# Engine ordering in the attention pipeline and PSUM access ordering and accumulation flags in the expert pipeline

A Trainium2 kernel in raw Bass, reviewed for correctness before it was run.

## The reference

~~~python
import numpy as np
import jax
import jax.numpy as jnp
def _softmax(x, axis=-1):
    return jax.nn.softmax(x, axis=axis)
def _gelu(x):
    return jax.nn.gelu(x, approximate=True)
def _silu(x):
    return jax.nn.silu(x)
def _sigmoid(x):
    return jax.nn.sigmoid(x)
def _layernorm(x, axis=-1, eps=1e-05):
    m = jnp.mean(x, axis=axis, keepdims=True)
    v = jnp.var(x, axis=axis, keepdims=True)
    return (x - m) / jnp.sqrt(v + eps)
def _scatter_add(tgt, idx, src, axis=0):
    return tgt.at[idx].add(src)
def _segment_sum(src, seg, n):
    return jax.ops.segment_sum(src, seg, n)
kernel_name = 'mk_lm_tower_d1_tok_ids768_r4_5d4cfe'
def setup_inputs(seed: int=0):
    np.random.seed(seed)
    _w = jnp.asarray
    def _rec_inputs():
        import jax
        import jax.numpy as jnp
        _rk = jax.random.key(seed)
        x = jax.random.randint(jax.random.fold_in(_rk, 1), (16, 128), 0, 30522, jnp.int32)
        mask_BS_i1_0 = jnp.where(jnp.ones((16, 128), dtype=bool), 1, 0).astype(jnp.int32)
        pos_BS = jnp.broadcast_to(jnp.arange(128, dtype=jnp.int32), (16, 128))
        return (x, mask_BS_i1_0, pos_BS)
    x, mask_BS_i1_0, pos_BS = _rec_inputs()
    def _L0_tok_setup():
        import jax, jax.numpy as jnp
        import numpy as np
        VOCAB = 30522
        MAX_POS = 128
        TYPE_VOCAB = 2
        HIDDEN = 192
        EPS = 1e-12
        key = jax.random.key(seed)
        k1, k2, k3, k4, k5, k6, k7 = jax.random.split(key, 7)
        B, S = (64, 128)
        input_ids = jax.random.randint(k1, (B, S), 0, VOCAB, dtype=jnp.int32)
        token_type_ids = jax.random.randint(k2, (B, S), 0, TYPE_VOCAB, dtype=jnp.int32)
        position_ids = jnp.broadcast_to(jnp.arange(S, dtype=jnp.int32), (B, S))
        word_emb = jax.random.normal(k3, (VOCAB, HIDDEN), dtype=jnp.float32) * 0.02
        pos_emb = jax.random.normal(k4, (MAX_POS, HIDDEN), dtype=jnp.float32) * 0.02
        type_emb = jax.random.normal(k5, (TYPE_VOCAB, HIDDEN), dtype=jnp.float32) * 0.02
        gamma = jnp.ones((HIDDEN,), dtype=jnp.float32) + 0.01 * jax.random.normal(k6, (HIDDEN,), dtype=jnp.float32)
        beta = 0.01 * jax.random.normal(k7, (HIDDEN,), dtype=jnp.float32)
        return {'input_ids': input_ids, 'token_type_ids': token_type_ids, 'position_ids': position_ids, 'word_emb': word_emb, 'pos_emb': pos_emb, 'type_emb': type_emb, 'gamma': gamma, 'beta': beta}
    _L0_tok_all = _L0_tok_setup()
    _L0_tok_in = {k: v for k, v in _L0_tok_all.items() if k in ('word_emb', 'pos_emb', 'type_emb', 'gamma', 'beta')}
    del _L0_tok_all
    def _L0_attn_setup():
        import jax, jax.numpy as jnp
        import numpy as np
        import math
        H = 12
        LOGIT_SCALE_MAX = math.log(1.0 / 0.01)
        def _normalize(t, eps=1e-12):
            n = jnp.linalg.norm(t, axis=-1, keepdims=True)
            return t / jnp.maximum(n, eps)
        key = jax.random.key(seed)
        ks = jax.random.split(key, 4)
        L, N, C = (256, 8, 192)
        scale = (C // H) ** (-0.5)
        return {'x': jax.random.normal(ks[0], (L, N, C), jnp.float32), 'in_proj_weight': jax.random.normal(ks[1], (3 * C, C), jnp.float32) * scale, 'in_proj_bias': jnp.zeros((3 * C,), jnp.float32), 'logit_scale': jnp.full((H, 1, 1), jnp.log(10.0), jnp.float32), 'head_scale': jnp.ones((H, 1, 1), jnp.float32), 'out_w': jax.random.normal(ks[2], (C, C), jnp.float32) * scale, 'out_b': jnp.zeros((C,), jnp.float32)}
    _L0_attn_all = _L0_attn_setup()
    _L0_attn_in = {k: v for k, v in _L0_attn_all.items() if k in ('in_proj_weight', 'in_proj_bias', 'logit_scale', 'head_scale', 'out_w', 'out_b')}
    del _L0_attn_all
    def _L0_ffn_setup():
        import jax, jax.numpy as jnp
        import numpy as np
        import math
        B, T, C = (8, 512, 192)
        E = 3
        HD = C // E
        TOPK = 2
        NGLOB = 4
        def _masked_softmax(att, mask):
            att = jnp.where(mask, -jnp.inf, att)
            return jax.nn.softmax(att, axis=-1)
        key = jax.random.key(seed)
        ks = jax.random.split(key, 16)
        s = 0.02
        return {'x': jax.random.normal(ks[0], (B, T, C), jnp.float32), 'Wqk': jax.random.normal(ks[1], (C, 2 * C), jnp.float32) * s, 'bqk': jnp.zeros((2 * C,), jnp.float32), 'Wv': jax.random.normal(ks[2], (E, C, HD), jnp.float32) * s, 'bv': jnp.zeros((E, HD), jnp.float32), 'conv_w': jax.random.normal(ks[3], (HD, 1, 3), jnp.float32) * s, 'conv_b': jnp.zeros((HD,), jnp.float32), 'glob': jax.random.normal(ks[4], (NGLOB, HD), jnp.float32) * 0.02, 'pos_bias': jnp.zeros((64, 64), jnp.float32), 'Wg1': jax.random.normal(ks[5], (C, 32), jnp.float32) * s, 'bg1': jnp.zeros((32,), jnp.float32), 'Wg2': jax.random.normal(ks[6], (32, E), jnp.float32) * s, 'bg2': jnp.zeros((E,), jnp.float32), 'Wp': jax.random.normal(ks[7], (C, C), jnp.float32) * s, 'bp': jnp.zeros((C,), jnp.float32)}
    _L0_ffn_all = _L0_ffn_setup()
    _L0_ffn_in = {k: v for k, v in _L0_ffn_all.items() if k in ('Wqk', 'bqk', 'Wv', 'bv', 'conv_w', 'conv_b', 'glob', 'pos_bias', 'Wg1', 'bg1', 'Wg2', 'bg2', 'Wp', 'bp')}
    del _L0_ffn_all
    return {'x': x, 'mask_BS_i1_0': mask_BS_i1_0, 'pos_BS': pos_BS, 'L0_tok_word_emb': _L0_tok_in['word_emb'], 'L0_tok_pos_emb': _L0_tok_in['pos_emb'], 'L0_tok_type_emb': _L0_tok_in['type_emb'], 'L0_tok_gamma': _L0_tok_in['gamma'], 'L0_tok_beta': _L0_tok_in['beta'], 'L0_attn_in_proj_weight': _L0_attn_in['in_proj_weight'], 'L0_attn_in_proj_bias': _L0_attn_in['in_proj_bias'], 'L0_attn_logit_scale': _L0_attn_in['logit_scale'], 'L0_attn_head_scale': _L0_attn_in['head_scale'], 'L0_attn_out_w': _L0_attn_in['out_w'], 'L0_attn_out_b': _L0_attn_in['out_b'], 'L0_ffn_Wqk': _L0_ffn_in['Wqk'], 'L0_ffn_bqk': _L0_ffn_in['bqk'], 'L0_ffn_Wv': _L0_ffn_in['Wv'], 'L0_ffn_bv': _L0_ffn_in['bv'], 'L0_ffn_conv_w': _L0_ffn_in['conv_w'], 'L0_ffn_conv_b': _L0_ffn_in['conv_b'], 'L0_ffn_glob': _L0_ffn_in['glob'], 'L0_ffn_pos_bias': _L0_ffn_in['pos_bias'], 'L0_ffn_Wg1': _L0_ffn_in['Wg1'], 'L0_ffn_bg1': _L0_ffn_in['bg1'], 'L0_ffn_Wg2': _L0_ffn_in['Wg2'], 'L0_ffn_bg2': _L0_ffn_in['bg2'], 'L0_ffn_Wp': _L0_ffn_in['Wp'], 'L0_ffn_bp': _L0_ffn_in['bp']}
def reference(x, mask_BS_i1_0, pos_BS, L0_tok_word_emb, L0_tok_pos_emb, L0_tok_type_emb, L0_tok_gamma, L0_tok_beta, L0_attn_in_proj_weight, L0_attn_in_proj_bias, L0_attn_logit_scale, L0_attn_head_scale, L0_attn_out_w, L0_attn_out_b, L0_ffn_Wqk, L0_ffn_bqk, L0_ffn_Wv, L0_ffn_bv, L0_ffn_conv_w, L0_ffn_conv_b, L0_ffn_glob, L0_ffn_pos_bias, L0_ffn_Wg1, L0_ffn_bg1, L0_ffn_Wg2, L0_ffn_bg2, L0_ffn_Wp, L0_ffn_bp):
    import jax
    import jax.numpy as jnp
    def _L0_tok_ref(input_ids, token_type_ids, position_ids, word_emb, pos_emb, type_emb, gamma, beta):
        import jax, jax.numpy as jnp
        import numpy as np
        VOCAB = 30522
        MAX_POS = 128
        TYPE_VOCAB = 2
        HIDDEN = 192
        EPS = 1e-12
        x = word_emb[input_ids] + type_emb[token_type_ids] + pos_emb[position_ids]
        mean = jnp.mean(x, axis=-1, keepdims=True)
        var = jnp.mean(jnp.square(x - mean), axis=-1, keepdims=True)
        y = (x - mean) * jax.lax.rsqrt(var + EPS)
        return y * gamma + beta
    def _L0_attn_ref(x, in_proj_weight, in_proj_bias, logit_scale, head_scale, out_w, out_b):
        import jax, jax.numpy as jnp
        import numpy as np
        import math
        H = 12
        LOGIT_SCALE_MAX = math.log(1.0 / 0.01)
        def _normalize(t, eps=1e-12):
            n = jnp.linalg.norm(t, axis=-1, keepdims=True)
            return t / jnp.maximum(n, eps)
        L, N, C = x.shape
        D = C // H
        qkv = x @ in_proj_weight.T + in_proj_bias
        q, k, v = jnp.split(qkv, 3, axis=-1)
        def to_heads(t):
            return t.reshape(L, N, H, D).transpose(1, 2, 0, 3)
        q, k, v = (to_heads(q), to_heads(k), to_heads(v))
        attn = jnp.einsum('nhld,nhmd->nhlm', _normalize(q), _normalize(k))
        ls = jnp.exp(jnp.minimum(logit_scale, LOGIT_SCALE_MAX))
        attn = attn * ls[None]
        attn = jax.nn.softmax(attn, axis=-1)
        o = jnp.einsum('nhlm,nhmd->nhld', attn, v)
        o = o * head_scale[None]
        o = o.transpose(2, 0, 1, 3).reshape(L, N, C)
        return o @ out_w.T + out_b
    def _L0_ffn_ref(x, Wqk, bqk, Wv, bv, conv_w, conv_b, glob, pos_bias, Wg1, bg1, Wg2, bg2, Wp, bp):
        import jax, jax.numpy as jnp
        import numpy as np
        import math
        B, T, C = (8, 512, 192)
        E = 3
        HD = C // E
        TOPK = 2
        NGLOB = 4
        def _masked_softmax(att, mask):
            att = jnp.where(mask, -jnp.inf, att)
            return jax.nn.softmax(att, axis=-1)
        Bx, Tx, Cx = x.shape
        scale = 1.0 / math.sqrt(HD)
        gate = jax.nn.softmax(jax.nn.relu(x @ Wg1 + bg1) @ Wg2 + bg2, axis=-1)
        top_w, top_i = jax.lax.top_k(gate, TOPK)
        top_w = jax.nn.softmax(top_w, axis=-1)
        qk = x @ Wqk + bqk
        q, k = (qk[..., :Cx], qk[..., Cx:])
        q = q.reshape(Bx, Tx, E, HD)
        k = k.reshape(Bx, Tx, E, HD)
        rows = jnp.arange(Tx)[:, None]
        ys = []
        for e in range(E):
            qe = q[:, :, e]
            ke = k[:, :, e]
            ve = x @ Wv[e] + bv[e]
            if e == 0:
                qc = jnp.transpose(qe, (0, 2, 1))
                qc = jax.lax.conv_general_dilated(qc, conv_w, window_strides=(1,), padding=((1, 1),), feature_group_count=HD, dimension_numbers=('NCH', 'OIH', 'NCH'))
                qe = jnp.transpose(qc + conv_b[None, :, None], (0, 2, 1))
            elif e == 1:
                gb = jnp.broadcast_to(glob[None], (Bx, NGLOB, HD))
                ke = jnp.concatenate([ke, gb], axis=1)
                ve = jnp.concatenate([ve, gb], axis=1)
            att = jnp.einsum('btd,bsd->bts', qe, ke) * scale
            if e == 2 and Tx <= 64:
                att = att + pos_bias[:Tx, :Tx][None]
            S = att.shape[-1]
            mask = jnp.arange(S)[None, :] > rows
            att = _masked_softmax(att, mask[None])
            ys.append(jnp.einsum('bts,bsd->btd', att, ve))
        ys = jnp.stack(ys, axis=2)
        w_e = jnp.sum(jax.nn.one_hot(top_i, E, dtype=x.dtype) * top_w[..., None], axis=-2)
        combined = (ys * w_e[..., None]).reshape(Bx, Tx, Cx)
        return combined @ Wp + bp
    h = _L0_tok_ref(x, mask_BS_i1_0, pos_BS, L0_tok_word_emb, L0_tok_pos_emb, L0_tok_type_emb, L0_tok_gamma, L0_tok_beta)
    h = h + _L0_attn_ref(_layernorm(h, axis=-1), L0_attn_in_proj_weight, L0_attn_in_proj_bias, L0_attn_logit_scale, L0_attn_head_scale, L0_attn_out_w, L0_attn_out_b)
    h = h + _L0_ffn_ref(_layernorm(h, axis=-1), L0_ffn_Wqk, L0_ffn_bqk, L0_ffn_Wv, L0_ffn_bv, L0_ffn_conv_w, L0_ffn_conv_b, L0_ffn_glob, L0_ffn_pos_bias, L0_ffn_Wg1, L0_ffn_bg1, L0_ffn_Wg2, L0_ffn_bg2, L0_ffn_Wp, L0_ffn_bp)
    return h
_drawn_inputs = setup_inputs
def setup_inputs(seed=0):
    import zlib
    import numpy as np
    out = dict(_drawn_inputs(seed))
    spreads = {'L0_attn_in_proj_bias': (0.0, 0.1),
     'L0_attn_logit_scale': (2.3025851249694824, 0.2),
     'L0_attn_head_scale': (1.0, 0.2),
     'L0_attn_out_b': (0.0, 0.8),
     'L0_ffn_bqk': (0.0, 0.8),
     'L0_ffn_bv': (0.0, 0.8),
     'L0_ffn_conv_b': (0.0, 0.8),
     'L0_ffn_pos_bias': (0.0, 0.1),
     'L0_ffn_bg1': (0.0, 0.8),
     'L0_ffn_bg2': (0.0, 0.8),
     'L0_ffn_bp': (0.0, 0.787)}
    factors = {'L0_tok_gamma': 4.691,
     'L0_tok_beta': 3.835,
     'L0_ffn_Wqk': 8.0,
     'L0_ffn_Wv': 8.0,
     'L0_ffn_conv_w': 8.0,
     'L0_ffn_Wg1': 8.0,
     'L0_ffn_Wg2': 8.0,
     'L0_ffn_Wp': 8.0}
    for name, (base, spread) in spreads.items():
        noise = np.random.default_rng([zlib.crc32(name.encode()), seed]).standard_normal(out[name].shape)
        drawn = base * np.exp(spread * noise) if base else spread * noise
        out[name] = jnp.asarray(drawn.astype(out[name].dtype))
    for name, factor in factors.items():
        out[name] = (out[name] * factor).astype(out[name].dtype)
    return out
~~~

## The kernel before

This version deadlocked:

~~~text
DeadlockException: Deadlock detected!
simulate(): machine quiescent with 38 timeline(s) still parked — deadlock:
  core 0 I-1242: parked on SemWait { wait: SyncWait { sync_type: semaphore, id: 126, ant_name: Some("squares_done"), wait_mode: sem_ge_imm, wait_value: Some(3), wait_reg: None }, receive_overhead_ns: 7 }
  core 0 I-1244: parked on DeviceAcquire { device: Engine { engine: DVE, component: WAIT_STAGE }, role: OTHER, parts: DeviceParts { mask: 65535, mode: 0 } }
  core 0 I-1246: parked on DeviceAcquire { device: Engine { engine: DVE, component: WAIT_STAGE }, role: OTHER, parts: DeviceParts { mask: 65535, mode: 0 } }
  core 0 I-1248: parked on DeviceAcquire { device: Engine { engine: DVE, component: WAIT_STAGE }, role: OTHER, parts: DeviceParts { mask: 65535, mode: 0 } }
  core 0 I-1250: parked on DeviceAcquire { device: Engine { engine: DVE, component: WAIT_STAGE }, role: OTHER, parts: DeviceParts { mask: 65535, mode: 0 } }
  core 0 I-1252: parked on DeviceAcquire { device: Engine { engine: DVE, component: WAIT_STAGE }, role: OTHER, parts: DeviceParts { mask: 65535, mode: 0 } }
  core 0 I-1254: parked on DeviceAcquire { device: Engine { engine: DVE, component: WAIT_STAGE }, role: OTHER, parts: DeviceParts { mask: 65535, mode: 0 } }
  core 0 I-2321: parked on DeviceAcquire { device: Engine { engine: PE, component: WAIT_STAGE }, role: OTHER, parts: DeviceParts { mask: 65535, mode: 0 } }
[cut]
~~~

Parts that the change does not touch are left out, as marked.

~~~python
from contextlib import ExitStack
import concourse.bass as bass
from concourse import mybir
ALU = mybir.AluOpType
ACT = mybir.ActivationFunctionType
AX = mybir.AxisListType
F32 = mybir.dt.float32
F32R = mybir.dt.float32r
F16 = mybir.dt.float16
BF16 = mybir.dt.bfloat16
I32 = mybir.dt.int32
U32 = mybir.dt.uint32
P = 128
LOG_SCALE_MAX = 4.605170185988092
MASK_Q, MASK_K = 128.0, 64.0
KEY_SCALE = 16.0
CAUSAL_OFF = -1.0e30
def block_kernel(nc, word_ids, type_ids, pos_ids, word_emb, pos_emb, type_emb, gamma, beta,
                 w_in, b_in, logit_scale, head_scale, w_out, b_out,
                 w_qk, b_qk, w_v, b_v, conv_w, conv_b, w_g1, b_g1, w_g2, b_g2, w_p, b_p,
                 h_scratch, out):
    C = word_emb.shape[1]
    T = word_ids.shape[1]
    H = logit_scale.shape[0]
    D = C // H
    L = out.shape[0]
    NPOS = P // L
    E = b_g2.shape[0]
    HD = C // E
    G1 = b_g1.shape[0]
    CB = C - P
    NG = 3
    J = H // 2
    U = L // 2
    NQKV = 3 * C
    NW2 = 3 * C + G1
    DA = D + 1
    ctx = ExitStack()
    with ctx:
        def sb(name, shape, dt=F32):
            return ctx.enter_context(nc.sbuf_tensor(name, shape, dt))
        def pb(name, shape, dt=F32):
            return ctx.enter_context(nc.psum_tensor(name, shape, dt))
        def sem(name):
            return ctx.enter_context(nc.semaphore(name))
# ... lines 46 to 60 left out
        ident_h = sb("ident_h", [P, P], F16)
        ident_b = sb("ident_b", [P, P], BF16)
        minus_half = sb("minus_half", [P, 2 * H])
        eps = sb("eps", [P, 3])
# ... lines 65 to 81 left out
        mm_lhs = sb("mm_lhs", [P, J, P], F16)
        causal = sb("causal", [P, 4, P], BF16)
        conv_c = sb("conv_c", [HD, 4])
        wg2_b = sb("wg2_b", [P, E, G1])
# ... lines 86 to 217 left out
        q_qk = sem("p_qk_done")
        q_vg = sem("p_vg_done")
        q_qe = sem("p_qk_copied")
        q_cv = sem("p_conv")
        q_rl = sem("p_relu")
        q_vc = sem("p_v_copied")
        q_gp = sem("p_gate_pool")
# ... lines 225 to 245 left out
        pV = psB
        pS = psS
        pP = [psC, psD]
        block = ctx.enter_context(nc.Block())
# ... lines 250 to 252 left out
        def steps(eng, stages, n, last):
# ... lines 254 to 259 left out
            with eng.Fori(lo, hi - 1, 2) as s:
                for k in range(2):
                    stages(s + k, (lo + k) % 2, lambda off: True)
            for s in range(hi, n + last):
                one(s)
# ... lines 265 to 312 left out
        def _(pool):
            pool.iota(iota_p[:], pattern=[[0, 1]], base=0, channel_multiplier=1,
                      allow_small_or_imprecise_dtypes=True).then_inc(s_pc, 1)
            pool.memset(minus_half[:], -0.5).then_inc(s_pc, 1)
            pool.memset(ident[:], 0.0).then_inc(s_pc, 1)
# ... lines 318 to 328 left out
            pool.tensor_copy(ident_h[:], ident[:]).then_inc(s_pc, 1)
            pool.tensor_copy(ident_b[:], ident[:]).then_inc(s_pc, 1)
            pool.memset(own_pos[:], 1.0).then_inc(s_pc, 1)
            pool.wait_ge(s_pc, 7)
# ... lines 333 to 374 left out
            pool.tensor_tensor(mm_lhs[:], mm_sel[:], mm_sum[:].unsqueeze(1).broadcast_to([P, J, P]), ALU.add).then_inc(s_pc, 1)
            pool.memset(causal[:], 0.0).then_inc(s_pc, 1)
            pool.wait_ge(s_pc, c0 + 13)
            pool.affine_select(out=causal[:], in_=causal[:], compare_op=ALU.is_ge, fill=CAUSAL_OFF, base=0,
                               pattern=[[0, 4], [-1, P]], channel_multiplier=1).then_inc(s_pc, 1)
            def rstd(ve, rs, mv, eps, s_in, v_in, s_own, t):
# ... lines 381 to 413 left out
            def gate(u, b):
                wait(pool, q_rl, u + 1)
                pool.tensor_tensor(p_rw[b][:], p_rl[b][:].unsqueeze(2).broadcast_to([P, 2, E, G1]),
                                   wg2_b[:].unsqueeze(1).broadcast_to([P, 2, E, G1]), ALU.mult).then_inc(q_gp, 1)
# ... lines 418 to 428 left out
        def _(act):
# ... lines 430 to 512 left out
            def p_hi(u, b):
                wait(act, q_xT, u + 1)
                wait(act, q_vg, u - 1)
                act.activation(p_xh[b][:].rearrange("p a n -> p (a n)"), pX[:], ACT.Copy).then_inc(q_hi, 1)
            def p_qkcopy(u, b):
# ... lines 518 to 522 left out
            def p_relu(u, b):
                wait(act, q_vg, u + 1)
                wait(act, q_gp, u - 1)
                vg = pV[:, 0:2 * (C + G1)].rearrange("p (a n) -> p a n", a=2)
                act.activation(p_rl[b][:], vg[:, :, C:C + G1], ACT.Relu).then_inc(q_rl, 1)
            def p_gate(u, b):
                wait(act, q_gd, 7 * u + 3)
# ... lines 530 to 559 left out
        def _(dve):
# ... lines 561 to 568 left out
            dve.tensor_scalar(lscale_min[:], lscale[:], LOG_SCALE_MAX, None, ALU.min).then_inc(s_cd, 1)
            dve.memset(qk_scale[:, H:2 * H], KEY_SCALE).then_inc(s_cd, 1)
            dve.wait_ge(s_tabs, 64)
            dve.tensor_tensor(type_diff[:], type_tab[:, 1, :], type_tab[:, 0, :], ALU.subtract).then_inc(s_cd, 1)
            dve.tensor_tensor(pos_tab0[:], pos_tab[:], type_tab[:, 0, :], ALU.add).then_inc(s_cd, 1)
            dve.tensor_copy(type_f[:], ids_t[:]).then_inc(s_cd, 1)
            for b in range(2):
                for tile in (xn[b], oa[b]):
                    dve.memset(tile[:, C:C + 1], 1.0)
                    dve.memset(tile[:, C + 1:2 * P], 0.0)
                for tile in (p_xn[b], p_y[b]):
                    dve.memset(tile[:, :, C:C + 1], 1.0)
                    dve.memset(tile[:, :, C + 1:2 * P], 0.0)
                dve.memset(vaug[b][:, :, D:DA], 1.0)
                dve.memset(p_v[b][:, :, HD:HD + 1], 1.0).then_inc(s_cd, 1)
            dve.wait_ge(s_cs, 3)
            dve.tensor_tensor(wi_lo[:], wi_f[:], wi_hi[:].bitcast(F32), ALU.subtract).then_inc(s_cd, 1)
            dve.wait_ge(s_wop, 16 * 8)
            for c in range(2):
                dve.tensor_scalar(wo_s[:, c, :], wo_f[:, c, :], hs_col[:, c:c + 1], None, ALU.mult).then_inc(s_cd, 1)
            dve.wait_ge(s_cs, 4)
            dve.tensor_tensor(w2_lo[:], w2_f[:], w2_hi[:].bitcast(F32), ALU.subtract).then_inc(s_cd, 1)
            def build_onehot(t, b):
                wait(dve, s_pos, t - 1)
                dve.tensor_scalar(onehot[b][:], pos_row[:, bass.ts(t, P)], iota_p[:, 0:1], None, ALU.is_equal).then_inc(s_oh, 1)
            def embed(t, b):
                if isinstance(t, int) and t < 3:
                    dve.wait_ge(s_word[t], 16)
                elif isinstance(t, int) and t == 3:
                    dve.wait_ge(s_word[3], 16 * (T - 3))
                dve.scalar_tensor_tensor(emb_a[b][:], type_diff[:], type_f[:, bass.ds(t, 1)],
                                         word[:, bass.ds(t, 1), :].rearrange("p a c -> p (a c)"), ALU.mult, ALU.add).then_inc(s_e1, 1)
                wait(dve, s_e1, 4 * t + 1)
                wait(dve, s_pos, t + 1)
                dve.tensor_tensor(emb_b[b][:], emb_a[b][:], psA[:, 0:C], ALU.add).then_inc(s_e1, 1)
                wait(dve, s_e1, 4 * t + 2)
                dve.bn_stats(st1[b][:], emb_b[b][:]).then_inc(s_e1, 1)
                wait(dve, s_e1, 4 * t + 3)
                if not isinstance(t, int) or t + 1 < T:
                    build_onehot(t + 1, 1 - b)
                dve.bn_aggr(mv1[b][:], st1[b][:]).then_inc(s_e1, 1)
            def normalise(t, b):
                wait(dve, s_ln1, 2 * t + 2)
                wait(dve, s_aff, 2 * (t - 2) + 1)
                dve.tensor_scalar(nrm[b][:], emb_b[b][:], mv1[b][:, 0:1], rs1[b][:, 0:1], ALU.subtract, ALU.mult).then_inc(s_nd, 1)
            def stats2(t, b):
                wait(dve, s_aff, 2 * t + 2)
                dve.bn_stats(st2[b][:], h0[:, bass.ds(t, 1), :].rearrange("p a c -> p (a c)")).then_inc(s_nd, 1)
            def stats2_end(t, b):
                if isinstance(t, int):
                    wait(dve, s_nd, 3 * t + 2)
                dve.bn_aggr(mv2[b][:], st2[b][:]).then_inc(s_nd, 1)
            def normalise2(t, b):
                wait(dve, s_ln2, 2 * t + 2)
                wait(dve, s_xT, t - 1)
                dve.tensor_scalar(xn[b][:, 0:C], h0[:, bass.ds(t, 1), :].rearrange("p a c -> p (a c)"), mv2[b][:, 0:1], rs2[b][:, 0:1],
                                  ALU.subtract, ALU.mult).then_inc(s_xn, 1)
            def x_lo(t, b):
                wait(dve, s_hi, t + 1)
                dve.tensor_tensor(xt_lo[b][:].rearrange("p a n -> p (a n)"), psB[:, 0:2 * P],
                                  xt_hi[b][:].bitcast(F32).rearrange("p a n -> p (a n)"), ALU.subtract).then_inc(s_lo, 1)
            def square_sums(t, b):
                wait(dve, s_sq, t + 1)
                dve.tensor_reduce(ssq[b][:], sq[b][:].rearrange("p (h d) -> p h d", d=D), AX.X, ALU.add).then_inc(s_ss, 1)
                wait(dve, s_ss, 2 * t + 1)
                dve.tensor_scalar(ssc[b][:], ssq[b][:], 1e-24, None, ALU.max).then_inc(s_ss, 1)
            def units(t, b):
                wait(dve, s_rn, 2 * t + 2)
                wait(dve, s_ul, 2 * (t - 1))
                dve.tensor_tensor(unit[b][:].rearrange("p (h d) -> p h d", d=D), qk3,
                                  rnk[b][:].unsqueeze(2).broadcast_to([P, 2 * H, D]), ALU.mult).then_inc(s_unit, 1)
            def maxima(t, b, g):
                wait(dve, s_sc, 3 * t + g + 1)
                wait(dve, s_mT, t - 1)
                dst = nmx[b][:].rearrange("q (p x) -> q p x", p=2)[:, :, 2 * g:2 * g + 2]
                dve.tensor_reduce(dst, psS[:, :, 0:2 * P].rearrange("q p (j c) -> q p j c", j=2), AX.X, ALU.max,
                                  negate=True).then_inc(s_mx, 1)
            def attn_out(t, b):
                wait(dve, s_pv, 3 * t + 3)
                dve.reciprocal(rsum[b][:].unsqueeze(2), pvo[:, :, D:DA]).then_inc(s_rc, 1)
                wait(dve, s_rc, t + 1)
                wait(dve, s_oT, t - 1)
                dve.tensor_tensor(oa[b][:, 0:C].rearrange("p (h d) -> p h d", d=D), pvo[:, :, 0:D],
                                  rsum[b][:].unsqueeze(2).broadcast_to([P, H, D]), ALU.mult).then_inc(s_oa, 1)
            def residual(t, b):
                wait(dve, s_pr, t + 1)
                if not isinstance(t, int) or t >= 2:
                    wait(dve, s_st1[b], (t - b) * 8)
                dve.tensor_tensor(h1t[b][:], psA[:, 0:C], h0[:, bass.ds(t, 1), :].rearrange("p a c -> p (a c)"), ALU.add).then_inc(s_h1, 1)
            dve.wait_ge(s_pc, 29)
            dve.wait_ge(s_cs, 2)
            dve.wait_ge(s_cd, 11)
            build_onehot(0, 0)
            def stages(s, b, on):
                if on(2):
                    units(s - 2, b)
                if on(0):
                    embed(s, b)
                if on(1):
                    x_lo(s - 1, 1 - b)
                if on(0):
                    normalise(s, b)
                if on(1):
                    square_sums(s - 1, 1 - b)
                if on(2):
                    maxima(s - 2, b, 0)
                if on(0):
                    stats2(s, b)
                if on(3):
                    attn_out(s - 3, 1 - b)
                if on(2):
                    if on(0):
                        wait(dve, s_nd, 3 * s + 2)
                    maxima(s - 2, b, 1)
                if on(0):
                    stats2_end(s, b)
                    normalise2(s, b)
                if on(2):
                    maxima(s - 2, b, 2)
                if on(3):
                    residual(s - 3, 1 - b)
            steps(dve, stages, T, 3)
            def p_stats(u, b):
                if isinstance(u, int):
                    dve.wait_ge(q_h[u // 2], 16)
                for a in range(2):
                    dve.bn_stats(p_st[b][:, a, :], hb[:, bass.ds(2 * u + a, 1), :].rearrange("p a c -> p (a c)")).then_inc(q_st, 1)
            def p_stats_end(u, b):
                for a in range(2):
                    if isinstance(u, int):
                        wait(dve, q_st, 4 * u + 1 + a)
                    dve.bn_aggr(p_mv[b][:, a, :], p_st[b][:, a, :]).then_inc(q_st, 1)
            def p_norm(u, b):
                wait(dve, q_rs, 2 * u + 2)
                wait(dve, q_xT, u - 1)
                for a in range(2):
                    dve.tensor_scalar(p_xn[b][:, a, 0:C], hb[:, bass.ds(2 * u + a, 1), :].rearrange("p a c -> p (a c)"), p_mv[b][:, a, 0:1],
                                      p_rs[b][:, a:a + 1], ALU.subtract, ALU.mult).then_inc(q_xn, 1)
            def p_lo(u, b):
                wait(dve, q_hi, u + 1)
                dve.tensor_tensor(p_xl[b][:].rearrange("p a n -> p (a n)"), pX[:],
                                  p_xh[b][:].bitcast(F32).rearrange("p a n -> p (a n)"), ALU.subtract).then_inc(q_lo, 1)
            def p_vcopy(u, b):
                wait(dve, q_vg, u + 1)
                wait(dve, q_pv, u - 1)
                vg = pV[:, 0:2 * (C + G1)].rearrange("p (a n) -> p a n", a=2)
                dve.tensor_copy(p_v[b][:, :, 0:HD].rearrange("p (a e) d -> p a e d", a=2),
                                vg[:, :, 0:C].rearrange("p a (e d) -> p a e d", e=E)).then_inc(q_vc, 1)
            def p_conv(u, b):
                wait(dve, q_qe, 3 * u + 1)
                q0 = p_qk[b][0:HD, 0, :].rearrange("p (a n) -> p a n", a=2)
                c = p_cv[b]
                wait(dve, q_sc, u - 1)
                dve.tensor_scalar(c[:], q0, conv_c[:, 1:2], conv_c[:, 3:4], ALU.mult, ALU.add).then_inc(q_cv, 1)
                wait(dve, q_cv, 3 * u + 1)
                dve.scalar_tensor_tensor(c[:, :, 1:P], q0[:, :, 0:P - 1], conv_c[:, 0:1], c[:, :, 1:P], ALU.mult, ALU.add).then_inc(q_cv, 1)
                wait(dve, q_cv, 3 * u + 2)
                dve.scalar_tensor_tensor(c[:, :, 0:P - 1], q0[:, :, 1:P], conv_c[:, 2:3], c[:, :, 0:P - 1], ALU.mult, ALU.add).then_inc(q_cv, 1)
            def bc(x):
                return x.unsqueeze(2).broadcast_to([P, 2, E])
            def three(x):
                return x.rearrange("p (a e) -> p a e", e=E)
            def p_gate(u, b):
                n = 7 * u
                wait(dve, q_gp, u + 1)
                dve.tensor_reduce(p_lg[b][:], p_rw[b][:].rearrange("p a e g -> p (a e) g"), AX.X, ALU.add).then_inc(q_gd, 1)
                wait(dve, q_gd, n + 1)
                dve.tensor_tensor(three(p_lb[b][:]), three(p_lg[b][:]), bg2_b[:].unsqueeze(1).broadcast_to([P, 2, E]), ALU.add).then_inc(q_gc, 1)
                wait(dve, q_gc, 3 * u + 1)
                dve.tensor_reduce(p_gm[b][:], three(p_lb[b][:]), AX.X, ALU.max, negate=True).then_inc(q_gd, 1)
                wait(dve, q_gd, n + 2)
                dve.tensor_tensor(three(p_gd[b][:]), three(p_lb[b][:]), bc(p_gm[b][:]), ALU.add).then_inc(q_gd, 1)
            def p_gate2(u, b):
                n = 7 * u
                wait(dve, q_ga, 2 * u + 1)
                dve.tensor_reduce(p_gs[b][:], three(p_ge[b][:]), AX.X, ALU.add).then_inc(q_gd, 1)
                wait(dve, q_gd, n + 4)
                dve.reciprocal(p_gr[b][:], p_gs[b][:]).then_inc(q_gd, 1)
                wait(dve, q_gd, n + 5)
                dve.tensor_tensor(three(p_g[b][:]), three(p_ge[b][:]), bc(p_gr[b][:]), ALU.mult).then_inc(q_gd, 1)
            def p_gate3(u, b):
                g3 = three(p_g[b][:])
                wait(dve, q_gd, 7 * u + 6)
                dve.tensor_tensor(p_mn[b][:], g3[:, :, 1:3], g3[:, :, 0:2], ALU.min).then_inc(q_kp, 1)
                wait(dve, q_kp, 4 * u + 1)
                dve.tensor_tensor(p_kp[b][:, :, 0:1], g3[:, :, 0:1], p_mn[b][:, :, 1:2], ALU.is_ge).then_inc(q_kp, 1)
                dve.tensor_tensor(p_kp[b][:, :, 2:3], g3[:, :, 2:3], p_mn[b][:, :, 0:1], ALU.is_gt).then_inc(q_kp, 1)
                wait(dve, q_kp, 4 * u + 3)
                dve.tensor_tensor(p_ks[b][:].unsqueeze(2), p_kp[b][:, :, 0:1], p_kp[b][:, :, 2:3], ALU.add).then_inc(q_kp, 1)
                wait(dve, q_kp, 4 * u + 4)
                dve.tensor_scalar(p_kp[b][:, :, 1:2], p_ks[b][:].unsqueeze(2), -1.0, 2.0, ALU.mult, ALU.add).then_inc(q_gc, 1)
                wait(dve, q_gc, 3 * u + 2)
                wait(dve, q_ga, 2 * u + 2)
                dve.tensor_tensor(three(p_ek[b][:]), three(p_eg[b][:]), p_kp[b][:], ALU.mult).then_inc(q_gc, 1)
                wait(dve, q_gc, 3 * u + 3)
                dve.tensor_reduce(p_es[b][:], three(p_ek[b][:]), AX.X, ALU.add).then_inc(q_ge, 1)
                wait(dve, q_ge, 2 * u + 1)
                dve.reciprocal(p_er[b][:], p_es[b][:]).then_inc(q_ge, 1)
                wait(dve, q_ge, 2 * u + 2)
                dve.tensor_tensor(three(p_w[b][:]), three(p_ek[b][:]), bc(p_er[b][:]), ALU.mult).then_inc(q_gd, 1)
            def p_shift(u, b):
                wait(dve, q_sc, u + 1)
                s4 = pS[:, 0, :].rearrange("p (i n) -> p i n", n=P)
                s2 = pS[:, 1, 0:2 * P].rearrange("p (i n) -> p i n", n=P)
                dve.tensor_reduce(p_nm[b][:, 0:4], s4, AX.X, ALU.max, negate=True).then_inc(q_nm, 1)
                dve.tensor_reduce(p_nm[b][:, 4:6], s2, AX.X, ALU.max, negate=True).then_inc(q_nm, 1)
                wait(dve, q_nm, 2 * u + 2)
                wait(dve, q_ex, u - 1)
                dve.tensor_tensor(p_sh[b][:, 0:4, :], s4, p_nm[b][:, 0:4].unsqueeze(2).broadcast_to([P, 4, P]), ALU.add)
                dve.tensor_tensor(p_sh[b][:, 4:6, :], s2, p_nm[b][:, 4:6].unsqueeze(2).broadcast_to([P, 2, P]), ALU.add).then_inc(q_sh, 1)
            def p_outs(u, b):
                pv = pQ[:, 0, 0:2 * E * (HD + 1)].rearrange("p (i d) -> p i d", d=HD + 1)
                wait(dve, q_pv, u + 1)
                dve.reciprocal(p_ri[b][:].unsqueeze(2), pv[:, :, HD:HD + 1]).then_inc(q_fc, 1)
                wait(dve, q_fc, 2 * u + 1)
                dve.tensor_tensor(p_fc[b][:], p_ri[b][:], p_w[b][:], ALU.mult).then_inc(q_fc, 1)
                wait(dve, q_fc, 2 * u + 2)
                wait(dve, q_yT, u - 1)
                dve.tensor_tensor(p_y[b][:, :, 0:C].rearrange("p a (e d) -> p a e d", e=E),
                                  pv[:, :, 0:HD].rearrange("p (a e) d -> p a e d", a=2),
                                  p_fc[b][:].rearrange("p (a e) -> p a e", a=2).unsqueeze(3).broadcast_to([P, 2, E, HD]), ALU.mult).then_inc(q_y, 1)
            def p_residual(u, b):
                wait(dve, q_pr, u + 1)
                if not isinstance(u, int) or u >= 2:
                    wait(dve, s_out[b], (u - b) * 8)
                dve.tensor_tensor(p_o[b][:], pV[:, 0:2 * C].rearrange("p (a n) -> p a n", a=2), hb[:, bass.ds(2 * u, 2), :], ALU.add).then_inc(q_o, 1)
            def stages2(s, b, on):
                if on(0):
                    p_stats(s, b)
                if on(1):
                    if on(0):
                        wait(dve, q_st, 4 * s + 2)
                    p_shift(s - 1, 1 - b)
                if on(0):
                    p_stats_end(s, b)
                    p_norm(s, b)
                    p_lo(s, b)
                    p_conv(s, b)
                    p_vcopy(s, b)
                    p_gate(s, b)
                if on(1):
                    p_outs(s - 1, 1 - b)
                if on(0):
                    p_gate2(s, b)
# ... lines 813 to 819 left out
        def _(pe):
            pe.wait_ge(s_pc, 4)
            pe.wait_ge(s_cd, 4)
            def pos_rows(t, b):
                wait(pe, s_oh, t + 1)
                wait(pe, s_nmt, t - 2)
                wait(pe, s_h1, t - 3)
                pe.matmul(psA[:, 0:C], onehot[b][:], pos_tab0[:], start=True, stop=True).then_inc(s_pos, 1)
            def x_transpose(t, b):
                wait(pe, s_xn, t + 1)
# ... lines 830 to 856 left out
            def scores(t, b, g):
                wait(pe, s_qkt, 3 * t + g + 1)
                wait(pe, s_mx, 3 * t + g)
                for j in range(2):
                    for p in range(2):
                        r = slice(64 * p, 64 * p + 64)
                        m = pe.matmul(psS[:, p, j * P:(j + 1) * P], qkt[b][r, g, j, :], qkt[b][r, g, 2 + j, :], start=True, stop=True)
                m.then_inc(s_sc, 1)
            def max_transpose(t, b):
                wait(pe, s_mx, 3 * t + 3)
                wait(pe, s_h1, t - 1)
                wait(pe, s_e1, 4 * (t + 2) + 2 if not isinstance(t, int) else 4 * min(t + 2, T - 1) + 2)
                pe.transpose(mtb, nmx[b][:], ident_h[:]).then_inc(s_mT, 1)
            def scores_t(t, b, g):
                wait(pe, s_nmt, t + 1)
                wait(pe, s_ex, 3 * t + g)
                for j in range(2):
                    for p in range(2):
                        r = slice(64 * p, 64 * p + 64)
                        rs = slice(64 * p, 64 * p + 3 * D)
                        o = psT[:, p, j * P:(j + 1) * P]
                        pe.matmul(o, mm_lhs[r, 2 * g + j, :], nmt[b][r, :], start=True, stop=False)
                        m = pe.matmul(o, qkt[b][rs, g, 2 + j, :], qkt[b][rs, g, j, :], start=False, stop=True)
                m.then_inc(s_st, 1)
            def weighted(t, b, g):
                wait(pe, s_ex, 3 * t + g + 1)
                if g == 0:
                    wait(pe, s_v, t + 2 if not isinstance(t, int) else min(t + 2, T))
                for j in range(2):
                    for p in range(2):
                        h = 4 * g + 2 * j + p
                        m = pe.matmul(pvo[:, h, :], et[b][:, 2 * g + j, p, :], vaug[b][:, h, :], start=True, stop=True)
                m.then_inc(s_pv, 1)
            def out_transpose(t, b):
                wait(pe, s_oa, t + 1)
                for c in range(2):
                    m = pe.transpose(psB[:, c * P:(c + 1) * P], oa[b][:, c * P:(c + 1) * P], ident[:])
                m.then_inc(s_oT, 1)
            def project(t, b):
                wait(pe, s_ot, t + 1)
                for c in range(2):
                    m = pe.matmul(psA[:, 0:C], ot[b][:, c, :], wo_s[:, c, :], start=(c == 0), stop=(c == 1))
                m.then_inc(s_pr, 1)
            def stages(s, b, on):
                if on(3):
                    scores_t(s - 3, 1 - b, 0)
                if on(0):
                    pos_rows(s, b)
                if on(1):
                    x_transpose(s - 1, 1 - b)
                if on(3):
                    scores_t(s - 3, 1 - b, 1)
                    weighted(s - 3, 1 - b, 0)
                    scores_t(s - 3, 1 - b, 2)
                    weighted(s - 3, 1 - b, 1)
                    weighted(s - 3, 1 - b, 2)
                if on(1):
                    qkv(s - 1, 1 - b)
                if on(2):
                    transposes(s - 2, b, 0)
                for g in range(NG):
                    if on(2):
                        scores(s - 2, b, g)
                        if g + 1 < NG:
                            transposes(s - 2, b, g + 1)
                if on(3):
                    wait(pe, s_qkt, 3 * (s - 3) + 6 if not isinstance(s, int) else 3 * min(s - 1, T))
                    out_transpose(s - 3, 1 - b)
                if on(2):
                    max_transpose(s - 2, b)
                if on(3):
                    wait(pe, s_nmt, s - 1 if not isinstance(s, int) else min(s - 1, T))
                    project(s - 3, 1 - b)
            pe.wait_ge(s_pc, 43)
            steps(pe, stages, T, 3)
            def p_xT(u, b):
                wait(pe, q_xn, 2 * u + 2)
                if isinstance(u, int) and u == 0:
                    pe.wait_ge(s_h1, T)
                    pe.wait_ge(s_cd, 11)
                wait(pe, q_yt, u - 1)
                for c in range(2):
                    for a in range(2):
                        o = 256 * c + P * a
                        m = pe.transpose(pX[:, o:o + P], p_xn[b][:, a, c * P:(c + 1) * P], ident[:])
                m.then_inc(q_xT, 1)
            def p_qkv(u, b):
                wait(pe, q_lo, u + 1)
                wait(pe, q_y, u - 1)
                wait(pe, q_o, u - 1)
                parts = [(p_xh[b], w2_hi), (p_xh[b], w2_lo), (p_xl[b], w2_hi)]
                n = len(parts) * 2
                for i in range(3):
                    o = pQ[:, i // 2, 256 * (i % 2):256 * (i % 2) + 256]
                    for k in range(n):
                        x, w = parts[k // 2]
                        m = pe.matmul(o, w[:, k % 2, i * P:(i + 1) * P], x[:, k % 2, :], start=(k == 0), stop=(k == n - 1))
                m.then_inc(q_qk, 1)
                for a in range(2):
                    o = pV[:, a * (C + G1):(a + 1) * (C + G1)]
                    for k in range(n):
                        x, w = parts[k // 2]
                        m = pe.matmul(o, x[:, k % 2, a * P:(a + 1) * P], w[:, k % 2, 2 * C:NW2], start=(k == 0), stop=(k == n - 1))
                m.then_inc(q_vg, 1)
            SLOTS = [(0, 0), (0, 2), (1, 0), (1, 2), (0, 1), (1, 1)]
            def p_scores(u, b):
                wait(pe, q_sh, u)
                wait(pe, q_cv, 3 * u + 3)
                wait(pe, q_qe, 3 * u + 3)
                pe.matmul(pS[:, 0, :], ident_b[:], causal[:].rearrange("p a n -> p (a n)"), start=True, stop=False)
                pe.matmul(pS[:, 1, 0:2 * P], ident_b[:], causal[:, 0:2, :].rearrange("p a n -> p (a n)"), start=True, stop=False)
                for i, (a, e) in enumerate(SLOTS):
                    col = slice(a * P, (a + 1) * P)
                    lhs = (p_cv[b][:, a, :], p_qk[b][HD:P, 0, col], p_qk[b][0:HD, 2, col])[e]
                    rhs = (p_qk[b][0:HD, 1, col], p_qk[b][HD:P, 1, col], p_qk[b][0:HD, 3, col])[e]
                    m = pe.matmul(pS[:, i // 4, (i % 4) * P:(i % 4 + 1) * P], lhs, rhs, start=False, stop=i in (3, 5), skip_group_check=True)
                m.then_inc(q_sc, 1)
            def p_pT(u, b):
                wait(pe, q_ex, u + 1)
                wait(pe, q_pt, 2 * u)
                for i in range(2 * E):
                    m = pe.transpose(pP[i // 3][:, (i % 3) * P:(i % 3 + 1) * P], p_ex[b][:, i, :], ident[:])
                m.then_inc(q_pT, 1)
            def p_pv(u, b):
                wait(pe, q_pt, 2 * u + 2)
                wait(pe, q_vc, u + 1)
                wait(pe, q_qe, 3 * (u + 2) if not isinstance(u, int) else 3 * min(u + 2, U))
                for i, (a, e) in enumerate(SLOTS):
                    k = a * E + e
                    m = pe.matmul(pQ[:, 0, k * (HD + 1):(k + 1) * (HD + 1)], p_pt[b][:, i, :], p_v[b][:, k, :], start=True, stop=True)
                m.then_inc(q_pv, 1)
            def p_yT(u, b):
                wait(pe, q_y, u + 1)
                wait(pe, q_lo, u + 2 if not isinstance(u, int) else min(u + 2, U))
                for c in range(2):
                    for a in range(2):
                        o = 256 * c + P * a
                        m = pe.transpose(pX[:, o:o + P], p_y[b][:, a, c * P:(c + 1) * P], ident[:])
                m.then_inc(q_yT, 1)
            def p_project(u, b):
                wait(pe, q_yt, u + 1)
                nxt = u + 2 if not isinstance(u, int) else min(u + 2, U)
                wait(pe, q_vc, nxt)
                wait(pe, q_rl, nxt)
                for a in range(2):
                    for c in range(2):
                        m = pe.matmul(pV[:, a * C:(a + 1) * C], p_yt[b][:, c, a * P:(a + 1) * P], wp_f[:, c, :], start=(c == 0), stop=(c == 1))
                m.then_inc(q_pr, 1)
            def stages2(s, b, on):
                if on(1):
                    p_scores(s - 1, 1 - b)
                if on(0):
                    p_xT(s, b)
                    p_qkv(s, b)
                if on(1):
                    p_pT(s - 1, 1 - b)
                    p_pv(s - 1, 1 - b)
                    p_yT(s - 1, 1 - b)
                    p_project(s - 1, 1 - b)
            steps(pe, stages2, U, 1)
_INS = ['word_ids', 'type_ids', 'pos_ids', 'word_emb', 'pos_emb', 'type_emb', 'gamma', 'beta',
        'w_in', 'b_in', 'logit_scale', 'head_scale', 'w_out', 'b_out', 'w_qk', 'b_qk', 'w_v', 'b_v',
        'conv_w', 'conv_b', 'w_g1', 'b_g1', 'w_g2', 'b_g2', 'w_p', 'b_p']
def kernel(**inputs):
    import numpy as _np
    import concourse.bacc as _bacc
    from concourse import mybir as _mybir
    from concourse.bass_utils import run_bass_kernel_spmd as _run
    a = {k: _np.asarray(v) for k, v in inputs.items()}
    seqs, positions = a['x'].shape
    near = 128 // seqs
    def by_tile(ids):
        return ids.reshape(seqs, positions // near, near).transpose(1, 2, 0)
    laid = {
        'word_ids': by_tile(a['x']).reshape(-1, 128).T,
        'type_ids': by_tile(a['mask_BS_i1_0']).reshape(-1, 128).T,
        'pos_ids': by_tile(a['pos_BS']).reshape(-1),
        'word_emb': a['L0_tok_word_emb'], 'pos_emb': a['L0_tok_pos_emb'], 'type_emb': a['L0_tok_type_emb'],
        'gamma': a['L0_tok_gamma'], 'beta': a['L0_tok_beta'],
        'w_in': a['L0_attn_in_proj_weight'].T, 'b_in': a['L0_attn_in_proj_bias'],
        'logit_scale': a['L0_attn_logit_scale'], 'head_scale': a['L0_attn_head_scale'],
        'w_out': a['L0_attn_out_w'].T, 'b_out': a['L0_attn_out_b'],
    }
    hd = a['L0_ffn_Wqk'].shape[1] // 6
    order = _np.concatenate([_np.arange(hd) + hd * e for e in (0, 1, 3, 4, 2, 5)])
    laid['w_qk'] = a['L0_ffn_Wqk'][:, order]
    laid['b_qk'] = a['L0_ffn_bqk'][order]
    laid['w_g2'] = a['L0_ffn_Wg2'].T
    for name, key in (('w_v', 'Wv'), ('b_v', 'bv'), ('conv_w', 'conv_w'), ('conv_b', 'conv_b'), ('w_g1', 'Wg1'),
                      ('b_g1', 'bg1'), ('b_g2', 'bg2'), ('w_p', 'Wp'), ('b_p', 'bp')):
        laid[name] = a['L0_ffn_' + key]
    nc = _bacc.Bacc("TRN2", target_bir_lowering=False, num_devices=1)
    arrays, args = {}, []
    for name in _INS:
        x = _np.ascontiguousarray(laid[name])
        arrays[f"in_{name}"] = x
        args.append(nc.dram_tensor(f"in_{name}", x.shape, _mybir.dt.from_np(x.dtype), kind="ExternalInput").ap())
    width = a['L0_tok_word_emb'].shape[1]
    args.append(nc.dram_tensor("h_scratch", (seqs * positions, width), _mybir.dt.float32, kind="Internal").ap())
    args.append(nc.dram_tensor("out_0", (seqs, positions, width), _mybir.dt.float32, kind="ExternalOutput").ap())
    block_kernel(nc, *args)
    r = _run(nc, [arrays], core_ids=[0])
    return r.results[0]["out_0"]
~~~

## The change

The edit lets the attention pipeline run past its first full stage by issuing the attention output of tile s-3 earlier on VectorE, right after the low half of the transposed input. PE can then reuse the PSUM that holds the weighted values before VectorE waits for the next tile's squares. In the expert pipeline, the value copy now follows the ScalarE relu that reads the same PSUM bank. The causal-mask and score matmuls are each closed as they are issued, and the scores still add onto the mask through the written bits.

~~~diff
--- before.py
+++ after.py
@@ -665,18 +665,18 @@
                 if on(0):
                     embed(s, b)
                 if on(1):
                     x_lo(s - 1, 1 - b)
+                if on(3):
+                    attn_out(s - 3, 1 - b)
                 if on(0):
                     normalise(s, b)
                 if on(1):
                     square_sums(s - 1, 1 - b)
                 if on(2):
                     maxima(s - 2, b, 0)
                 if on(0):
                     stats2(s, b)
-                if on(3):
-                    attn_out(s - 3, 1 - b)
                 if on(2):
                     if on(0):
                         wait(dve, s_nd, 3 * s + 2)
                     maxima(s - 2, b, 1)
@@ -708,9 +708,9 @@
                 wait(dve, q_hi, u + 1)
                 dve.tensor_tensor(p_xl[b][:].rearrange("p a n -> p (a n)"), pX[:],
                                   p_xh[b][:].bitcast(F32).rearrange("p a n -> p (a n)"), ALU.subtract).then_inc(q_lo, 1)
             def p_vcopy(u, b):
-                wait(dve, q_vg, u + 1)
+                wait(dve, q_rl, u + 1)
                 wait(dve, q_pv, u - 1)
                 vg = pV[:, 0:2 * (C + G1)].rearrange("p (a n) -> p a n", a=2)
                 dve.tensor_copy(p_v[b][:, :, 0:HD].rearrange("p (a e) d -> p a e d", a=2),
                                 vg[:, :, 0:C].rearrange("p a (e d) -> p a e d", e=E)).then_inc(q_vc, 1)
@@ -962,15 +962,15 @@
             def p_scores(u, b):
                 wait(pe, q_sh, u)
                 wait(pe, q_cv, 3 * u + 3)
                 wait(pe, q_qe, 3 * u + 3)
-                pe.matmul(pS[:, 0, :], ident_b[:], causal[:].rearrange("p a n -> p (a n)"), start=True, stop=False)
-                pe.matmul(pS[:, 1, 0:2 * P], ident_b[:], causal[:, 0:2, :].rearrange("p a n -> p (a n)"), start=True, stop=False)
+                pe.matmul(pS[:, 0, :], ident_b[:], causal[:].rearrange("p a n -> p (a n)"), start=True, stop=True, skip_group_check=True)
+                pe.matmul(pS[:, 1, 0:2 * P], ident_b[:], causal[:, 0:2, :].rearrange("p a n -> p (a n)"), start=True, stop=True, skip_group_check=True)
                 for i, (a, e) in enumerate(SLOTS):
                     col = slice(a * P, (a + 1) * P)
                     lhs = (p_cv[b][:, a, :], p_qk[b][HD:P, 0, col], p_qk[b][0:HD, 2, col])[e]
                     rhs = (p_qk[b][0:HD, 1, col], p_qk[b][HD:P, 1, col], p_qk[b][0:HD, 3, col])[e]
-                    m = pe.matmul(pS[:, i // 4, (i % 4) * P:(i % 4 + 1) * P], lhs, rhs, start=False, stop=i in (3, 5), skip_group_check=True)
+                    m = pe.matmul(pS[:, i // 4, (i % 4) * P:(i % 4 + 1) * P], lhs, rhs, start=False, stop=True, skip_group_check=True)
                 m.then_inc(q_sc, 1)
             def p_pT(u, b):
                 wait(pe, q_ex, u + 1)
                 wait(pe, q_pt, 2 * u)
~~~

## The check

The check is the build for the chip, then a run in the instruction-level simulator with its race detector on. The run must end, and the outputs must be finite and agree with the reference within bounds. The ways it can end:

A. it passes
B. a data race: two accesses to the same memory (SBUF, PSUM or DRAM) that nothing orders, a PSUM bank conflict among them
C. a semaphore race: a wait that different increments can meet, or an increment or clear that is not ordered with a wait and can change what the wait sees
D. deadlock or hang: instructions wait on each other for ever, whether the build finds the cycle, the simulator stops, or the run times out
E. NaN or inf turns up in an output or on the way
F. wrong values: finite, but they differ from the reference by more than the check allows
G. a read of memory that was never written or still holds another tile's data, or an access out of bounds
H. the build refuses the kernel: no space, an operand or instruction that the hardware rules do not allow, or a check of the builder such as low-precision accumulation
I. the chip stops the program with an error

## The review, before the run

**The old stall.** VectorE stopped on `squares_done` >= 3. That is `square_sums(2)` at s=3, the first stage with `on(3)`. `weighted` waits `s_v` >= t+2, so `pvo` appears to reuse the PSUM of v. `qkv(2)` (body not shown) would then have to wait for `attn_out(0)`, which stood behind `square_sums(2)`. That explains the stall at exactly this count.

**The new order.** `attn_out(s-3)` needs `s_pv` >= 3(s-3)+3.
- PE issues `weighted(s-3, 2)` before `qkv(s-1)`.
- It depends on the exponentials of s-3, on `s_nmt` >= s-2, and on `s_v` >= s-1, whose producers belong to stage s-1.
- `x_lo(s-1)`, now just ahead of it, waits on `s_hi` for the high half made from the output of `x_transpose(s-1)`, which PE also issues before `weighted`.
- Nothing visible on this path needs `normalise(s)` or anything later on VectorE.
- ScalarE must run the exponentials of s-3 before the squares of s-1. PE's order already required that.

**Moved code, local hazards.** Safe.
- `oa[b]` is guarded by `wait(dve, s_oT, t - 1)` and `rsum` by `s_rc`.
- `stats2` to `stats2_end` is still covered by `wait(dve, s_nd, 3 * s + 2)` in the loop and by the integer branch outside it.

**Tail of phase 1 (T=16, s=16..18).** The clamps hold: `s_e1` reaches 4·15+2, `s_qkt` 48, `s_v` 16 and `s_nmt` 16. Each is at most what is produced.

**psA.** The chain embed, `max_transpose`, `nmt`, `project`, `residual`, next `pos_rows` is closed by `s_e1`, `s_nmt`, `s_pr` and `s_h1`.

**pV (phase 2).** Before the edit, ScalarE's relu and VectorE's copy could both read this bank after `q_vg`, which the Trainium skill's PSUM page counts as a collision even for two reads.
- `wait(dve, q_rl, u + 1)` orders them, and it implies `q_vg` through `p_relu`.
- It adds no cycle, because the next call, `p_gate(u)`, already needs `q_gp`, which needs `q_rl`.
- `p_project` waits for both `q_vc` and `q_rl` of the next pair. `p_qkv` waits `q_o`.

**pS.**
- The causal matmul with `start=True` sets the written bits over 512 and 256 columns. The six `start=False` matmuls then add. The skill's PSUM page says the stop flag has no effect on those bits.
- Reuse is guarded by `wait(pe, q_sh, u)`, which follows both reads in `p_shift`.
- The first four slots use rows 0-63 in bank 0 and the last two use rows 64-127 in bank 1, so two row tiles do not share a bank.

**pQ and pX.**
- `p_pv` waits `q_qe` of the next pair, and `p_qkv` waits `q_y`.
- `p_yT` waits the next `q_lo`, and `p_xT` waits `q_yt` >= u-1.

**Counts.** Per pair, `q_gd` gets 7, `q_gc` 3, `q_kp` 4, `q_ge` 2, `q_cv` 3 and `q_st` 4. All match the wait values. In the last step `p_outs(7)` reads `p_w` without its own `q_gd` wait, but it waits `q_fc` from a later VectorE instruction.

**Numerics.**
- The mask value -1e30 stays finite and its exponential is 0.
- The top-2 logic handles ties as `top_k` does.
- The global keys are always masked, and the position bias is not used at length 128.

**Least trust.** Phase 2 was not reached by the previous run, and the ScalarE stage order is not shown.
- If ScalarE placed the second gate exponential before the copies of the transposed probabilities, `p_outs` would hang.
- `p_stats` waits `q_h[u // 2]` only for integer u, so loop trips rely on an earlier semaphore covering the remaining loads of `hb`. That definition is not shown either.
- The visible waits leave no hole.

Chances: A 0.57, B 0.13, C 0.02, D 0.11, E 0.03, F 0.08, G 0.02, H 0.03, I 0.01.

Forecast: A

## The result

The version passed the check.

## Why

**The earlier hang.** The log shows I-1242 parked on `squares_done` >= 3, with later instructions queued for the DVE wait stage. `square_sums(t)` holds `wait(dve, s_sq, t + 1)`, so the value 3 gives t=2, which is stage s=3. That `s_sq` is the semaphore named `squares_done` is read from its use, because its definition is left out.

In the old VectorE order at s=3, `square_sums(2)` stands before `attn_out(0)`. On PE, `weighted(0, 2)` stands before `qkv(2)`. The squares of tile 2 need the output of `qkv(2)`. `weighted` waits on `s_v` for t+2, so `pvo` appears to reuse the PSUM of v, and `qkv(2)` must then wait until `attn_out(0)` has read it. VectorE waited for squares that could not start until a later VectorE instruction had run.

**What decides it.** Moving `attn_out` is the only edit in the attention phase, and the stop was in that phase. The hang is gone, so the move removed it. The call now stands after `x_lo(s - 1, 1 - b)` and before `normalise` and `square_sums`. Its input wait `wait(dve, s_pv, 3 * t + 3)` is met by PE work issued before `qkv(s-1)`, so the cycle is open. Putting the call back behind `square_sums` restores the order that hung.

**Buffers of the moved call.** `oa[b]` is protected by `wait(dve, s_oT, t - 1)`, and `rsum` by `wait(dve, s_rc, t + 1)`. In loop trips the `st2` result still reaches `stats2_end` through `wait(dve, s_nd, 3 * s + 2)`.

**pV.** `p_relu` and `p_vcopy` read the same bank from two engines. Both used to wait only for `q_vg` as the producer. Now `wait(dve, q_rl, u + 1)` puts the copy after the relu, and `q_rl` follows `q_vg` inside `p_relu`. No cycle is added: `p_gate`, the next VectorE call, already needed `q_gp`, which follows `q_rl`; the printed waits of `p_relu(u)`, on `q_vg` and on `q_gp` of an earlier pair, do not need `p_vcopy(u)`; and the run ended. Going back to `q_vg` would leave no printed wait that orders the two reads (not run; the old version stopped in the earlier phase).

**pS.** The causal matmuls use `start=True` and the six score matmuls `start=False`, all in PE order, so the scores add onto the mask. A `start=True` on a score would overwrite the mask in its columns and give wrong values (not run). The order of `SLOTS` keeps rows 0-63 in bank 0 and rows 64-127 in bank 1 for the scores. `wait(pe, q_sh, u)` holds the next pair until `p_shift` has read both banks.

**Other PSUM reuse.** `p_project` waits for the next pair's `q_vc` and `q_rl`. `p_qkv` waits on `q_y` and `q_o`. `p_pv` waits for the next pair's `q_qe`.

**Not settled.** The old version reached the simulator, so its build did not refuse the old `stop` flags. Whether the simulator would have objected to them is not run, nor is the new version with the old flags. The bodies of `qkv` and most of ScalarE's order are not printed; for them the pass is the only evidence.

## On a chip

The run shows ordering and values in the simulator only. The Trainium skill's page "ScalarE: Activation LUTs" describes `Exp` as a table fit with its own error budget, and nothing shown says whether the simulator reproduces that fit, so the margin on a chip is open.

## The review in hindsight

The forecast was right. The deciding step was the first one: turning `squares_done` >= 3 into `square_sums(2)` at s=3, then checking that `x_lo`, now just ahead of `attn_out`, and on PE the `weighted` calls before `qkv` need nothing visible that comes later on VectorE. The second was seeing that `p_gate` already depended on `q_rl`; to rule out a cycle, the review also had to say that `p_relu(u)` does not wait for `p_vcopy(u)`, and it left that out.

One real gap: H was given 0.03 without an argument. The review cited that the stop flag has no effect on the written bits, but did not say how the simulator's group check would treat `start=False` after a closed group. The argument `skip_group_check=True`, now on all eight matmuls, was there to quote. Its doubts about the unseen ScalarE order and the `hb` loads were stated as doubts, and the run cleared them.

## What to carry to other kernels

When software-pipelined stages share PSUM, compare the in-order list of each engine with the others: an instruction that frees a bank must not stand behind a wait whose producer needs that bank. Turn a parked semaphore value into a tile and a stage before reading the code. When two engines read one PSUM bank, order the reads as well, and check that the new wait's producer does not itself need, directly or through other engines, the instruction that now waits or one queued behind it.
